# A change to a kernel

A Trainium2 kernel in Tile. Each change is traced through the code before it is run; then its result is given, and at the end why.

## The inputs

From the reference program:

~~~python
kernel_name = 'mk_conv_attn_hybrid_d2_conv_nchw256_99c4c0'
~~~

The reference program's inputs, by name, type and shape:

~~~text
x: float32 [2, 256, 48, 48]
L0_conv_Wq: float32 [256, 256]
L0_conv_bq: float32 [256]
L0_conv_Wk: float32 [256, 256]
L0_conv_bk: float32 [256]
L0_conv_Wv: float32 [256, 256]
L0_conv_bv: float32 [256]
L0_conv_Wp: float32 [64, 2]
L0_conv_bp: float32 [64]
L0_conv_Wfc: float32 [2304, 256]
L0_conv_w1: float32 [256, 1, 3, 3]
L0_conv_w2: float32 [256, 1, 3, 3]
L0_conv_rate1: float32 []
L0_conv_rate2: float32 []
L1_attn_W_in: float32 [1160, 256]
L1_attn_conv_w: float32 [640, 4]
L1_attn_conv_b: float32 [640]
L1_attn_dt_bias: float32 [8]
L1_attn_A_log: float32 [8]
L1_attn_Dp: float32 [8]
L1_attn_gnorm_w: float32 [512]
L1_attn_norm_w: float32 [256]
L1_attn_W_out: float32 [256, 512]
L1_ffn_Wg: float32 [256, 8]
L1_ffn_bg: float32 [8]
L1_ffn_W1: float32 [8, 256, 1024]
L1_ffn_b1: float32 [8, 1024]
L1_ffn_W2: float32 [8, 1024, 256]
L1_ffn_b2: float32 [8, 256]
~~~

## The kernel

This version passes the check below. Parts that the changes do not touch are left out, as marked.

~~~python
from contextlib import ExitStack
import numpy as np
import concourse.bass as bass
import concourse.tile as tile
from concourse import mybir
from concourse._compat import with_exitstack
F32 = mybir.dt.float32
I32 = mybir.dt.int32
AF = mybir.ActivationFunctionType
ALU = mybir.AluOpType
AX = mybir.AxisListType
P = 128
B, C, H, W = 2, 256, 48, 48
N = H * W
NH = C // P
HD = 64
PAD = 3
HP = H + 2 * PAD
QR, QC = 8, 16
KR, KC = QR + 2 * PAD, QC + 2 * PAD
# ... lines 21 to 27 stand in the diff
NM = CONV // P
ZH = DI // 2
ZG = ZH + SH
XBC = 2 * ZG
DPROJ = XBC + CONV
NJ = 3
TB = NJ * P
NBLK = N // TB
GRP = 6
E, HID = 8, 1024
NHC = HID // P
TR = 256
CAP = B * N
PART = CAP + TR
NT = 2 * B * N // TR + E - 1
NROWS = E * PART + (E - 1) * TR
XW = C + E + 1
WCOL = NH * HID + NHC * C + NHC + C + E
F32_EPS = float(np.finfo(np.float32).eps)
# ... lines 47 to 53 stand in the diff
    _n += _k
NVEC = _n
# ... lines 56 to 62 stand in the diff
NROW = _n
_CST = {}
_n = 0
for _name, _k in (
    ("ident", P), ("le", P), ("gt", P), ("group", P), ("amask", NKEY), ("rank", E),
    ("base", E), ("thr", CAP // TR), ("tri", E * E), ("tid", NT), ("part", 1),
):
    _CST[_name] = (_n, _n + _k)
    _n += _k
NCST = _n
def bcast(ap, axis, shape):
    return ap.unsqueeze(axis).to_broadcast(shape)
def together(*streams):
    streams = list(streams)
    while streams:
        for s in list(streams):
            if next(s, StopIteration) is StopIteration:
                streams.remove(s)
        yield
def interleave(*streams):
    for _ in together(*streams):
        pass
class Kernel:
    def __init__(self, ctx, tc, ins, out):
        self.ctx, self.tc, self.nc = ctx, tc, tc.nc
        self.ins, self.out = ins, out
    def pool(self, name, bufs, ctx=None, **kw):
        return (ctx or self.ctx).enter_context(self.tc.tile_pool(name=name, bufs=bufs, **kw))
    def bank(self):
        return self.ps.tile([P, 512], F32, tag="bank", name="bank")
    def banks(self):
        return self.ps2.tile([P, 2, 512], F32, tag="banks", name="banks")
    def setup(self):
        nc, ins = self.nc, self.ins
        self.ps = self.pool("ps", 4, space=bass.MemoryType.PSUM)
        self.ps2 = self.pool("ps2", 2, space=bass.MemoryType.PSUM)
        self.const = const = self.pool("const", 1)
        self.small = self.pool("small", 4)
        cst = const.tile([P, NCST], F32, name="cst")
        nc.sync.dma_start(cst, ins["cst"])
        vec = const.tile([P, NVEC], F32, name="vec")
        nc.sync.dma_start(vec, ins["vec"])
        row = const.tile([P, NROW], F32, name="row")
        nc.sync.dma_start(row, ins["row"].to_broadcast([P, NROW]))
        self.c = {k: cst[:, a:b] for k, (a, b) in _CST.items()}
# ... lines 108 to 111 left out
        nc.vector.memset(self.half, -0.5)
        self.ones = const.tile([P, P], F32, name="ones")
        nc.vector.memset(self.ones, 1.0)
    def rsqrt(self, out, in_, eps, scale=1.0):
        nc = self.nc
        k = in_.shape[-1]
        t = self.small.tile([P, k], F32, tag=f"rs{k}", name="rs")
        nc.vector.tensor_scalar(t, in_, scale, eps, ALU.mult, ALU.add)
        nc.gpsimd.tensor_tensor(out, t, self.half[:, :k], ALU.pow)
    def layer0(self, ctx):
# ... lines 122 to 152 stand in the diff
        st = self.small.tile([P, 6, 6], F32, tag="gst", name="gst")
        for i in range(6):
            nc.vector.bn_stats(st[:, i, :], x[:, i * 384 : (i + 1) * 384])
        mv = self.small.tile([P, 2], F32, tag="gmv", name="gmv")
        nc.vector.bn_aggr(mv, st)
        ps = self.bank()
        nc.tensor.matmul(ps[:, 0:1], lhsT=self.c["group"], rhs=mv[:, 0:1], start=True, stop=True)
        mean = self.small.tile([P, 1], F32, tag="gmean", name="gmean")
        nc.vector.tensor_copy(mean, ps[:, 0:1])
        d = self.small.tile([P, 1], F32, tag="gd", name="gd")
        nc.vector.tensor_sub(d, mv[:, 0:1], mean)
        vd = self.small.tile([P, 1], F32, tag="gvd", name="gvd")
        nc.vector.scalar_tensor_tensor(vd, d, d, mv[:, 1:2], ALU.mult, ALU.add)
        ps = self.bank()
# ... lines 167 to 173 stand in the diff
        )
        mid = slice(PAD, PAD + H)
        for j in range(PAD):
            nc.gpsimd.tensor_copy(xp[:, mid, j : j + 1], xp[:, mid, 2 * PAD - j : 2 * PAD - j + 1])
            lo, hi = PAD + W + j, PAD + W - 2 - j
            nc.gpsimd.tensor_copy(xp[:, mid, lo : lo + 1], xp[:, mid, hi : hi + 1])
# ... lines 180 to 308 stand in the diff
                for i, (kr, nr) in enumerate(KCH):
                    nk = nr * KC
                    nc.tensor.matmul(
                        po[j * HD : (j + 1) * HD, :P], lhsT=val[:nk, i, a * HD : (a + 1) * HD], rhs=pt[:nk, j, i, :],
# ... lines 313 to 319 stand in the diff
        win = wts.tile([P, NH, DPROJ], F32, name="win")
        nc.sync.dma_start(win, ins["W_in"].rearrange("(h p) o -> p h o", p=P))
        wout = wts.tile([P, DI // P, C + E], F32, name="wout")
        nc.sync.dma_start(wout[:, :, :C], ins["W_out"].rearrange("(h p) o -> p h o", p=P))
        na = wts.tile([P, SH], F32, name="na")
        nc.scalar.activation(na, r["A_log"], AF.Exp)
        nc.vector.tensor_scalar(na, na, -1.0, None, ALU.mult)
        sw = wts.tile([P, E], F32, name="sw")
        self.l1 = dict(win=win, wout=wout, na=na, sw=sw)
    def scale_weights(self):
        nc, l1, v = self.nc, self.l1, self.v
        wg = [l1["win"][:, k, ZG + ZH : XBC] for k in range(NH)]
        ps = self.bank()
        for k in range(NH):
            nc.tensor.matmul(ps[:, :E], lhsT=self.ones, rhs=wg[k], start=k == 0, stop=k == NH - 1)
        nc.vector.tensor_copy(l1["sw"], ps[:, :E])
# ... lines 336 to 342 stand in the diff
            ps = self.bank()
            for k in range(NH):
                nc.tensor.transpose(ps[:, k * P : (k + 1) * P], w[:, k * P : (k + 1) * P], self.ident)
            nc.scalar.copy(turned, self.halves(ps[:, :C]))
            ps = self.bank()
            for k in range(NH):
                nc.tensor.matmul(ps[:, :E], lhsT=turned[:, k, :], rhs=wg[k], start=k == 0, stop=k == NH - 1)
            nc.vector.tensor_copy(l1["wout"][:, m, C:], ps[:, :E])
    def transposes(self, out, pieces, engine=None):
        nc = self.nc
        ps = self.bank()
        n = 0
        for piece in pieces:
            k = piece.shape[0]
            nc.tensor.transpose(ps[: piece.shape[-1], n : n + k], piece, self.ident[:k, :k])
            n += k
        (engine or nc.scalar.copy)(out, ps[:, :n])
    def halves(self, ap):
        return ap.rearrange("p (k q) -> p k q", k=NH)
    def residual(self, c):
        b, j = divmod(c, NBLK * NJ)
# ... lines 364 to 367 left out
    def mamba(self, ctx):
        self.m = self.pool("m", 2, ctx)
        self.blocks, self.chunks = {}, {}
        nblk, nchunk = B * NBLK, B * NBLK * NJ
# ... lines 372 to 376 left out
        gate = iter(())
        for step in range(-NJ * 2, nchunk + 4):
            for p in reversed(range(len(front))):
                k, r = divmod(step + len(front) - 1 - p, NJ)
                if r == 0 and 0 <= k < nblk:
                    front[p](k)
                    next(gate, None)
            for stage, lag in stages:
                c = step - lag
                if 0 <= c < nchunk:
                    if stage == self.out_stage and c in starts:
                        self.group = dict(first=c, n=groups[starts.index(c)])
                    stage(c)
                next(gate, None)
            done = step - 3
            if done in starts[1:] or done == nchunk:
                for _ in gate:
                    pass
                gate = self.gate(self.group)
        for _ in gate:
            pass
    def norms(self, k):
        nc, small = self.nc, self.small
        b, blk = divmod(k, NBLK)
        t = self.m.tile([P, NJ, C], F32, tag="t", name="t", bufs=2)
        st = small.tile([P, NJ, 6], F32, tag="lst", name="lst")
        mv = small.tile([P, NJ, 2], F32, tag="lmv", name="lmv")
        for j in range(NJ):
            cols = slice(blk * TB + j * P, blk * TB + (j + 1) * P)
            self.transposes(t[:, j, :], [self.x[b][:, h, cols] for h in range(NH)])
# ... lines 407 to 416 left out
        nc.vector.tensor_scalar(rs1, rs, 1.0, None, ALU.add)
# ... lines 418 to 431 left out
        nc.vector.tensor_tensor(msw, bcast(mean, 2, [P, NJ, E]), bcast(self.l1["sw"], 1, [P, NJ, E]), ALU.mult)
        self.blocks[k] = dict(t=t, kap=kap, msw=msw)
    def project_0(self, k):
        nc, block = self.nc, self.blocks[k]
        t = block.pop("t")
# ... lines 437 to 439 left out
        else:
            nc.vector.tensor_copy(xn[:, :, 0:3], self.blocks[k - 1]["xn"][:, :, TB:])
# ... lines 442 to 444 left out
        block["bc"] = self.m.tile([P, TB], F32, tag="bc", name="bc", bufs=3)
        for m in range(2):
            self.convolve(block, m)
    def project_1(self, k):
        nc, block = self.nc, self.blocks[k]
# ... lines 450 to 454 left out
        ct = block["ct"] = self.m.tile([DS, TB], F32, tag="ct", name="ct", bufs=3)
        nc.sync.dma_start(ct, bc[DS:P, :])
    def convolve(self, block, m):
        nc = self.nc
        xn, win = block["xn"], self.l1["win"]
        ps = self.bank()
        self.project(ps[:, : TB + 3], lambda k: win[:, k, XBC + m * P : XBC + (m + 1) * P], lambda k: xn[:, k, :])
        wc = self.v["conv_w"][:, 4 * m : 4 * m + 4]
        out = block["xc"][:, m, :] if m < NM - 1 else block["bc"]
        nc.scalar.activation(
            out, ps[:, 3 : TB + 3], AF.Identity, bias=self.v["conv_b"][:, m : m + 1], scale=wc[:, 3:4]
        )
        for i in range(3):
            nc.vector.scalar_tensor_tensor(out, ps[:, i : i + TB], wc[:, i : i + 1], out, ALU.mult, ALU.add)
    def gates(self, block, j):
        nc = self.nc
        xn, win = block["xn"], self.l1["win"]
        cols = slice(3 + j * P, 3 + (j + 1) * P)
        ps = self.banks()
        for h in range(2):
            self.project(
                ps[:, h, :ZG], lambda k: xn[:, k, cols], lambda k: win[:, k, h * ZG : (h + 1) * ZG]
            )
        z = block["z", j] = self.m.tile([P, DI], F32, tag="z", name="z", bufs=7)
        nc.scalar.activation(z.rearrange("p (h q) -> p h q", h=2), ps[:, :, :ZH], AF.Silu)
        if j == 0:
            block["dt"] = self.small.tile([P, NJ, SH], F32, tag="dt", name="dt")
            block["gp"] = self.small.tile([P, NJ, E], F32, tag="gp", name="gp")
        nc.vector.tensor_tensor(block["dt"][:, j, :], ps[:, 0, ZH:ZG], self.r["dt_bias"], ALU.add)
        nc.vector.scalar_tensor_tensor(
            block["gp"][:, j, :], ps[:, 1, ZH:ZG], block["kap"][:, j : j + 1], block["msw"][:, j, :],
            ALU.mult, ALU.add,
        )
    def gates_0(self, k):
        for j in range(2):
            self.gates(self.blocks[k], j)
    def gates_1(self, k):
        nc, block = self.nc, self.blocks[k]
# ... lines 493 to 495 left out
        a = block["a"] = self.small.tile([P, NJ, SH], F32, tag="a", name="a")
        nc.vector.tensor_tensor(a, dt, bcast(self.l1["na"], 1, [P, NJ, SH]), ALU.mult)
    def sums(self, k):
        nc, small, block = self.nc, self.small, self.blocks[k]
        n = NJ * SH
        a = block["a"].rearrange("p j s -> p (j s)")
        ps = self.bank()
# ... lines 503 to 505 left out
        ex = block["ex"] = small.tile([P, 2, NJ, SH], F32, tag="ex", name="ex")
        nc.scalar.activation(ex.rearrange("p i j s -> p (i j s)"), ps[:, : 2 * n], AF.Exp)
        et = block["et"] = small.tile([DS, NJ, SH], F32, tag="et", name="et")
        nc.scalar.activation(et.rearrange("p j s -> p (j s)"), ps[:DS, 2 * n : 3 * n], AF.Exp)
    def softplus(self, x):
        nc, small = self.nc, self.small
        e, w, c = (small.tile([P, NJ, SH], F32, tag=f"sp{k}", name=f"sp{k}") for k in range(3))
        nc.vector.tensor_scalar(e, x, -1.0, None, ALU.mult)
        nc.vector.tensor_tensor(e, e, x, ALU.min)
        nc.scalar.activation(e, e, AF.Exp)
# ... lines 516 to 525 left out
    def token_stage(self, c):
        nc, hp = self.nc, self.hp
        block, j = self.blocks[c // NJ], c % NJ
        cols = slice(j * P, (j + 1) * P)
# ... lines 530 to 549 left out
        nc.gpsimd.tensor_tensor(hp(y), hp(xt), bcast(self.r["Dp"], 2, wide), ALU.mult)
    def decay_stage(self, c):
        nc, ch = self.nc, self.chunks[c]
        block, cols, al = ch["block"], ch["cols"], ch.pop("al")
# ... lines 554 to 568 left out
        block, j, y = ch["block"], ch["j"], ch["y"]
# ... lines 570 to 584 left out
    def y_stage(self, c):
        nc, ch = self.nc, self.chunks[c]
        mt, xd, y = ch.pop("mt"), ch.pop("xd"), ch["y"]
        py = self.bank()
        for s in range(SH):
            cols = slice(s * HD, (s + 1) * HD)
            nc.tensor.matmul(py[:, cols], lhsT=mt[:, s, :], rhs=xd[:, cols], start=True, stop=True)
        nc.vector.tensor_add(y, py, y)
        nc.gpsimd.tensor_mul(y, y, ch["block"]["z", ch["j"]])
        sq = self.m.tile([P, DI], F32, tag="sq", name="sq", bufs=1)
        ss = self.small.tile([P, 1], F32, tag="ss", name="ss")
        nc.scalar.activation(sq, y, AF.Square, accum_out=ss)
# ... lines 597 to 607 left out
        block, yt, rg = ch["block"], ch["yt"], ch["rg"]
# ... lines 609 to 612 left out
        ps = self.bank()
# ... lines 614 to 626 left out
    def gate(self, group):
        nc, small = self.nc, self.small
        n, first = group["n"], group["first"]
        shape = [P, n, E]
# ... lines 631 to 641 left out
        nc.vector.tensor_tensor(lg, lg, bcast(self.r["bg"], 1, shape), ALU.add)
# ... lines 643 to 654 left out
        def first_max(name, x):
            top, oh, pick = new(f"top{name}"), new(f"oh{name}", E), new(f"pick{name}")
# ... lines 657 to 672 left out
        ps = self.bank()
        flat = cnt.rearrange("p j e -> p (j e)")
        nc.tensor.matmul(ps[:, 0 : n * E], lhsT=self.c["le"], rhs=flat, start=True, stop=True)
        nc.tensor.matmul(ps[:, n * E : 2 * n * E], lhsT=self.ones, rhs=flat, start=True, stop=True)
        nc.vector.tensor_scalar(sm, e, 1.0, None, ALU.add)
        nc.vector.reciprocal(sm, sm)
        nc.vector.tensor_tensor(w, oh2, bcast(e, 2, shape), ALU.mult)
        nc.vector.tensor_add(w, oh1, w)
        nc.vector.tensor_tensor(u2[:, :n, C : C + E], w, bcast(sm, 2, shape), ALU.mult)
        yield
        place = new("place", E)
        for i in range(n):
            nc.vector.tensor_add(place[:, i, :], ps[:, i * E : (i + 1) * E], self.taken)
            nc.vector.tensor_add(self.taken, ps[:, (n + i) * E : (n + i + 1) * E], self.taken)
            if i == 2:
                yield
        rowf, rows = new("rowf", 2), new("rows", 2, dtype=I32)
        for k, oh in enumerate((oh1, oh2)):
            nc.vector.tensor_tensor(oh, oh, place, ALU.mult)
            nc.vector.tensor_reduce(rowf[:, :, k], oh, AX.X, ALU.add)
        nc.vector.tensor_copy(rows, rowf)
        for i in range(n):
            for k in range(2):
                put = nc.gpsimd.indirect_dma_start(
                    self.xs, bass.IndirectOffsetOnAxis(ap=rows[:, i, k : k + 1], axis=0), u2[:, i, :], None
                )
                self.tc.declare_no_dep(put.ins, group="rows", reason="every row of the table is written once")
                self.tc.add_to_no_dep_group("rows", put.ins)
            yield
    def plan(self):
        nc, small = self.nc, self.small
        n, k, tri, tid = P, CAP // TR, self.c["tri"], self.c["tid"]
        rows = small.tile([n, E], F32, tag="prows", name="prows", bufs=1)
        nc.vector.tensor_sub(rows, self.taken, self.c["base"])
        full = small.tile([n, E, k], F32, tag="pfull", name="pfull", bufs=1)
        nc.vector.tensor_tensor(full, bcast(rows, 2, [n, E, k]), bcast(self.c["thr"], 1, [n, E, k]), ALU.is_gt)
        tiles = small.tile([n, E], F32, tag="ptiles", name="ptiles", bufs=1)
        nc.vector.tensor_reduce(tiles, full, AX.X, ALU.add)
        nc.vector.tensor_scalar(tiles, tiles, 1.0, None, ALU.max)
        sums = small.tile([n, E, E], F32, tag="psums", name="psums", bufs=1)
        nc.vector.tensor_tensor(sums, bcast(tiles, 1, [n, E, E]), tri.rearrange("p (a b) -> p a b", a=E), ALU.mult)
        end = small.tile([n, E], F32, tag="pend", name="pend", bufs=1)
        nc.vector.tensor_reduce(end, sums, AX.X, ALU.add)
        shape = [n, NT, E]
        done = small.tile(shape, F32, tag="pdone", name="pdone", bufs=1)
        nc.vector.tensor_tensor(done, bcast(tid, 2, shape), bcast(end, 1, shape), ALU.is_ge)
        which = small.tile([n, NT], F32, tag="pwhich", name="pwhich", bufs=1)
        nc.vector.tensor_reduce(which, done, AX.X, ALU.add)
        nc.vector.tensor_tensor(done, done, bcast(end, 1, shape), ALU.mult)
        begin = small.tile([n, NT], F32, tag="pbegin", name="pbegin", bufs=1)
# ... lines 723 to 725 left out
        nc.vector.scalar_tensor_tensor(begin, which, float(PART), begin, ALU.mult, ALU.add)
        nc.vector.tensor_scalar(which, which, float(E - 1), float(P), ALU.min, ALU.mult)
        where = small.tile([n, 2, NT], I32, tag="pwhere", name="pwhere", bufs=1)
        ends = small.tile([n, E], I32, tag="pends", name="pends", bufs=1)
        nc.vector.tensor_scalar(ends, self.taken, 1.0, None, ALU.add)
        nc.vector.tensor_copy(where[:, 0, :], begin)
        nc.vector.tensor_copy(where[:, 1, :], which)
        return where, ends
    def value(self, ap, engines, most):
        loads, v = self.nc.values_load_multi_w_load_instructions(
            ap, engines, min_val=0, max_val=most, bass_reorder=False,
            skip_runtime_bounds_check_because="plan() computes it from counts that sum to 2 B N",
# ... lines 738 to 741 left out
    def expert_rows(self, rows):
        return rows.rearrange("(j p) c -> p j c", p=P)
    def experts(self, ctx):
        nc, ins = self.nc, self.ins
        hp = self.pool("eh", 2, ctx)
        ew = self.pool("ew", 2, ctx)
        where, ends = self.plan()
        sp = [mybir.EngineType.SP]
        shape = [P, TR // P, E]
        fetched, turned, hidden = {}, {}, {}
        def fill(e):
            row = self.value(ends[0:1, e : e + 1], sp, NROWS - TR)
            put = self.tc.keep_in_program_order(
                nc.sync.dma_start(
                    self.expert_rows(self.xs[bass.ds(row, TR), :]), bcast(self.none, 1, [P, TR // P, XW])
                )
            )
            self.tc.declare_no_dep(put.ins, group="fill", reason="every part of the table has its own")
            self.tc.add_to_no_dep_group("fill", put.ins)
        def fetch(i):
            x = hp.tile([P, TR // P, XW], F32, tag="ex", name="ex", bufs=3)
# ... lines 763 to 766 left out
            row = self.value(where[0:1, 0, i : i + 1], sp, NROWS - TR)
            part = self.value(where[0:1, 1, i : i + 1], sp, (E - 1) * P)
            nc.sync.dma_start(x, self.expert_rows(self.xs[bass.ds(row, TR), :]))
            wt = ew.tile([P, WCOL], F32, tag="wt", name="wt")
            self.tc.keep_in_program_order(nc.sync.dma_start(wt, ins["We"][bass.ds(part, P), :]))
            fetched[i] = x, wt
        def turn(i):
            x, wt = fetched[i]
            xt = hp.tile([P, NH, TR], F32, tag="ext", name="ext")
            self.transposes(
                xt.rearrange("p k q -> p (k q)"),
                [x[:, j, k * P : (k + 1) * P] for k in range(NH) for j in range(TR // P)], nc.vector.tensor_copy,
            )
            own = hp.tile(shape, F32, tag="own", name="own")
            nc.vector.tensor_tensor(own, x[:, :, C : C + E], bcast(wt[:, WCOL - E :], 1, shape), ALU.mult)
            weight = hp.tile([P, TR // P], F32, tag="weight", name="weight")
            nc.vector.tensor_reduce(weight, own, AX.X, ALU.add)
            turned[i] = xt, weight
        def up(i):
            xt, wt = turned[i][0], fetched[i][1]
            w1 = wt[:, : NH * HID].rearrange("p (k o) -> p k o", k=NH)
            b1 = wt[:, WCOL - C - NHC - E : WCOL - C - E]
            hid = hidden[i] = hp.tile([P, NHC, TR], F32, tag="hid", name="hid")
            for c in range(NHC):
                ps = self.bank()
                for k in range(NH):
                    nc.tensor.matmul(
                        ps[:, :TR], lhsT=w1[:, k, c * P : (c + 1) * P], rhs=xt[:, k, :],
                        start=k == 0, stop=k == NH - 1,
                    )
                nc.scalar.activation(hid[:, c, :], ps[:, :TR], AF.Gelu, bias=b1[:, c : c + 1])
        def down(i):
            (x, wt), weight, hid = fetched.pop(i), turned.pop(i)[1], hidden.pop(i)
            w2 = wt[:, NH * HID : NH * HID + NHC * C].rearrange("p (k o) -> p k o", k=NHC)
            b2 = wt[:, WCOL - C - E : WCOL - E]
            y = hp.tile([P, TR // P, C], F32, tag="ey", name="ey")
            for j in range(TR // P):
                po = self.ps2.tile([P, 2, 512], F32, tag="banks", name="po")[:, 0, :C]
                for c in range(NHC):
                    nc.tensor.matmul(
                        po, lhsT=hid[:, c, j * P : (j + 1) * P], rhs=w2[:, c, :], start=c == 0, stop=c == NHC - 1
                    )
                nc.vector.tensor_add(y[:, j, :], po, b2)
                nc.vector.tensor_scalar(y[:, j, :], y[:, j, :], weight[:, j : j + 1], None, ALU.mult)
                token = x[:, j, XW - 1 :].bitcast(I32)
                nc.gpsimd.indirect_dma_start(
                    self.acc, bass.IndirectOffsetOnAxis(ap=token, axis=0), y[:, j, :], None, compute_op=ALU.add
# ... lines 814 to 816 left out
        turn(0)
# ... lines 818 to 820 left out
        for i in range(NT):
            up(i)
            if i + 1 < NT:
                turn(i + 1)
# ... lines 825 to 827 left out
        blocks = []
        for g in range(B * NBLK):
            t = hp.tile([P, NJ, C], F32, tag="t", name="t", bufs=B * NBLK)
            nc.sync.dma_start(t, self.acc[g * TB : (g + 1) * TB, :].rearrange("(j p) c -> p j c", p=P))
            blocks.append(t)
        for g, t in enumerate(blocks):
            b, blk = divmod(g, NBLK)
            for k in range(NH):
                o = hp.tile([P, TB], F32, tag="o", name="o", bufs=6)
                self.transposes(
                    o, [t[:, j, k * P : (k + 1) * P] for j in range(NJ)], (nc.scalar.copy, nc.vector.tensor_copy)[k]
                )
                nc.sync.dma_start(self.out[b, k * P : (k + 1) * P, blk * TB : (blk + 1) * TB], o)
    def run(self):
        nc = self.nc
        self.setup()
        xpool = self.pool("x", 1)
        self.x = [xpool.tile([P, NH, N], F32, name=f"x{b}") for b in range(B)]
        for b in range(B):
            for h in range(NH):
# ... lines 848 to 853 stand in the diff
        nc.sync.dma_start(self.acc[B * N :, :], self.none[:, :C])
        nc.vector.tensor_scalar(self.none[:, XW - 1 :].bitcast(I32), self.c["part"], float(B * N), None, ALU.add)
        for i in range(E - 1):
            rows = self.xs[E * PART + i * TR : E * PART + (i + 1) * TR, :]
            nc.sync.dma_start(self.expert_rows(rows), bcast(self.none, 1, [P, TR // P, XW]))
        with ExitStack() as l0:
            self.layer0(l0)
        up = self.pool("route", 1)
        self.taken = up.tile([P, E], F32, name="taken")
        nc.vector.tensor_copy(self.taken, self.c["base"])
        self.first_weights = self.pool("ew0", 1).tile([P, WCOL], F32, name="wt")
        nc.sync.dma_start(self.first_weights, self.ins["We"][0:P, :])
# ... lines 866 to 868 left out
            self.experts(ffn)
@with_exitstack
def tile_kernel(ctx, tc, ins, out):
    Kernel(ctx, tc, ins, out).run()
def _constants():
    i = np.arange(P)
    le = (i[:, None] <= i[None, :]).astype(np.float32)
    group = np.where(i[:, None] // 8 == i[None, :] // 8, np.float32(1 / 8), np.float32(0)).astype(np.float32)
    q, key = np.arange(QR * QC), np.arange(NKEY)
# ... lines 878 to 884 stand in the diff
             "base": np.tile(np.arange(E, dtype=np.float32) * PART - 1, (P, 1)),
             "thr": np.tile(np.arange(CAP // TR, dtype=np.float32) * TR, (P, 1)),
             "tri": np.tile(np.tril(np.ones((E, E), np.float32)).reshape(1, -1), (P, 1)),
             "part": np.arange(P, dtype=np.float32)[:, None],
# ... lines 889 to 897 stand in the diff
    at = lambda k: i["L1_attn_" + k]
    ff = lambda k: i["L1_ffn_" + k]
# ... lines 900 to 906 stand in the diff
    rows = lambda a: a.reshape(E, -1, P, a.shape[-1]).transpose(0, 2, 1, 3).reshape(E, P, -1)
    experts = np.concatenate(
        [rows(ff("W1")), rows(ff("W2")), ff("b1").reshape(E, NHC, P).transpose(0, 2, 1),
# ... lines 910 to 916 stand in the diff
    z, xbc, dt = w[:, :DI], w[:, DI : DI + CONV], w[:, DI + CONV :]
    w_in = np.concatenate([z[:, :ZH], dt, z[:, ZH:], ff("Wg"), xbc], axis=1)
# ... lines 919 to 925 stand in the diff
        "row": np.concatenate([row[k] for k in _ROW])[None, :],
        **_constants(),
    }
    return {k: np.ascontiguousarray(a) for k, a in out.items()}
def kernel(**inputs):
    import concourse.bacc as bacc
    from concourse.bass_utils import run_bass_kernel_spmd
    arrays = _arrays(inputs)
    nc = bacc.Bacc("TRN2", target_bir_lowering=False, num_devices=1)
    ins = {
        k: nc.dram_tensor(f"in_{k}", a.shape, mybir.dt.from_np(a.dtype), kind="ExternalInput").ap()
        for k, a in arrays.items()
    }
    out = nc.dram_tensor("out", (B, C, N), F32, kind="ExternalOutput").ap()
    with tile.TileContext(nc) as tc:
        tile_kernel(tc, ins, out)
    r = run_bass_kernel_spmd(nc, [{f"in_{k}": a for k, a in arrays.items()}], core_ids=[0])
    return r.results[0]["out"].reshape(B, C, H, W)
~~~

## The check

Each version is built for the chip and then run in the instruction-level simulator with its race detector on. The run must end, and the outputs must be finite and agree with the reference within bounds. A version can fail by a data race, a semaphore race, a deadlock, NaN or inf, wrong values, a read of memory that it has not written, or a refusal by the build. The simulator fills memory that was never written with NaN and refuses most reads of bytes that still belong to an earlier tile. Tile gives a tile its slot at its first write; tiles of one tag take their slots in the order in which the code first writes them, while other ready work may be reordered; a deadlock over slots is found when the kernel is built.

## Change 1, to the kernel above

~~~diff
--- before.py
+++ after.py
@@ -21,7 +21,10 @@
 NKEY = KR * KC
 KCH = ((0, 5), (5, 5), (10, 4))
 NRB, NCB = H // QR, W // QC
-NATT = 3
+NBQ = NRB * NCB
+KG = 9
+VR = 18
+CR = 24
 NEG = -3.0e38
 DI, DS, SH = 512, 64, 8
 CONV = DI + 2 * DS
@@ -47,7 +50,7 @@
 _VEC = {}
 _n = 0
 for _name, _k in (
-    ("bq", NH), ("bk", NH), ("bp", 1), ("w1", NH * 9), ("w2", NH * 9), ("norm_w", NH),
+    ("bq", NH), ("bk", NH), ("bv", NH), ("bp", 1), ("w1", NH * 9), ("w2", NH * 9), ("norm_w", NH),
     ("gnorm_w", DI // P), ("conv_w", NM * 4), ("conv_b", NM),
 ):
     _VEC[_name] = (_n, _n + _k)
@@ -56,7 +59,7 @@
 _ROW = {}
 _n = 0
 for _name, _k in (
-    ("bv", C), ("dt_bias", SH), ("A_log", SH), ("Dp", SH), ("bg", E), ("rate1", 1), ("rate2", 1),
+    ("dt_bias", SH), ("A_log", SH), ("Dp", SH), ("bg", E), ("rate1", 1), ("rate2", 1),
 ):
     _ROW[_name] = (_n, _n + _k)
     _n += _k
@@ -122,31 +125,77 @@
         nc, ins, v, r = self.nc, self.ins, self.v, self.r
         wts = self.pool("l0w", 1, ctx)
         self.xpp = self.pool("xpp", 1, ctx)
-        self.att = self.pool("att", NATT, ctx)
+        self.att = self.pool("att", 3, ctx)
         w = {}
         for k in ("Wq", "Wk", "Wv"):
             w[k] = wts.tile([P, NH, C], F32, name=k)
             nc.scalar.dma_start(w[k], ins[k].rearrange("(h p) o -> p h o", p=P))
-        wp = wts.tile([2, P], F32, name="wp")
+        wp = wts.tile([1, 2, P], F32, name="wp")
         nc.scalar.dma_start(wp, ins["Wp"])
-        pos = self.xpp.tile([2, HP, HP], F32, tag="kp0", name="pos")
-        nc.scalar.dma_start(pos, ins["pos"].rearrange("a (r c) -> a r c", r=HP))
+        pos = wts.tile([1, 2, HP], F32, name="pos")
+        nc.scalar.dma_start(pos, ins["pos"])
         bq8 = wts.tile([P, NH], F32, name="bq8")
-        nc.vector.tensor_scalar(bq8, v["bq"], HD ** -0.5, None, ALU.mult)
+        nc.vector.tensor_scalar(bq8, v["bq"], -(HD ** -0.5), None, ALU.mult)
         bkp = wts.tile([P, NH], F32, name="bkp")
         nc.vector.tensor_scalar(bkp, v["bk"], v["bp"], None, ALU.add)
         w2r = wts.tile([P, NH * 9], F32, name="w2r")
         nc.vector.tensor_scalar(w2r, v["w2"], r["rate2"], None, ALU.mult)
-        pe = wts.tile([P, HP, HP], F32, name="pe")
-        for g in range(6):
-            ps = self.bank()
-            nc.tensor.matmul(ps[:, : 9 * HP], lhsT=wp, rhs=pos[:, 9 * g : 9 * g + 9, :], start=True, stop=True)
-            nc.scalar.copy(pe[:, 9 * g : 9 * g + 9, :], ps[:, : 9 * HP].rearrange("p (r c) -> p r c", r=9))
-        self.l0 = dict(w, bq8=bq8, bkp=bkp, w2r=w2r, pe=pe)
+        bv1 = wts.tile([P, NH], F32, name="bv1")
+        nc.vector.tensor_scalar(bv1, v["bv"], r["rate1"], None, ALU.mult)
+        nc.gpsimd.tensor_scalar(w["Wv"], w["Wv"], r["rate1"], None, ALU.mult)
+        pcol = wts.tile([P, HP], F32, name="pcol")
+        ps = self.bank()
+        nc.tensor.matmul(ps[:, :HP], lhsT=wp[:, 0, :], rhs=pos[:, 0, :], start=True, stop=True)
+        nc.vector.tensor_copy(pcol, ps[:, :HP])
+        self.l0 = dict(w, bq8=bq8, bkp=bkp, w2r=w2r, bv1=bv1, pcol=pcol, wp=wp, pos=pos)
+        self.kp = [self.xpp.tile([P, HP, HP], F32, name=f"kp{h}") for h in range(NH)]
+        self.xp, self.q, self.att_blocks = {}, {}, {}
+        self.copied = [0] * B
+        nblk = B * NBQ
+        late = {}
         for b in range(B):
-            self.layer0_image(b)
+            at = b * NBQ
             if b == 0:
-                self.scale_weights()
+                self.group_norm(b, 0)
+                self.group_norm(b, 1)
+                for g in range(2):
+                    self.keys(b, g)
+                self.queries(b, 0)
+                pairs = [[0, 1, 2, 3]] + [[2 * n + 4, 2 * n + 5] for n in range(4)]
+                for n, some in enumerate(pairs):
+                    late.setdefault(n, []).extend((self.values, b, p) for p in some)
+            else:
+                for h in range(NH):
+                    late.setdefault(at - 15 + h, []).append((self.group_norm, b, h))
+                for p in range(12):
+                    late.setdefault(at - 12 + p, []).append((self.values, b, p))
+                for g in range(2):
+                    late.setdefault(at - 8 + 3 * g, []).append((self.keys, b, g))
+                late.setdefault(at - 2, []).append((self.queries, b, 0))
+            for rb in range(1, NRB):
+                late.setdefault(at + NCB * rb - 2, []).append((self.queries, b, rb))
+                if rb < NRB - 1:
+                    late.setdefault(at + NCB * rb - 1 - NCB * (rb > 0), []).append((self.keys, b, rb + 1))
+        late.setdefault(8, []).append((self.scale_weights,))
+        convs = {}
+        for step in range(nblk + 3):
+            b, i = divmod(step, NBQ)
+            if b < B and i == 0:
+                conv = convs[b] = self.conv_steps(b)
+            ops = iter(range(4 if step < nblk else 0))
+            def tap():
+                if next(ops, None) is not None:
+                    next(conv, None)
+            for stage, lag in ((self.mix, 3), (self.turn, 2), (self.weigh, 1), (self.score, 0)):
+                if 0 <= step - lag < nblk:
+                    stage(step - lag, tap)
+            for what, *args in late.pop(step, ()):
+                what(*args)
+            for _ in range(4):
+                tap()
+            if i == NBQ - 1:
+                for _ in conv:
+                    pass
     def group_norm(self, b, h):
         nc = self.nc
         x = self.x[b][:, h, :]
@@ -167,7 +216,7 @@
         nc.tensor.matmul(ps[:, 0:1], lhsT=self.c["group"], rhs=vd, start=True, stop=True)
         rstd = self.small.tile([P, 1], F32, tag="grstd", name="grstd")
         self.rsqrt(rstd, ps[:, 0:1], 1e-5)
-        xp = self.xpp.tile([P, HP, HP], F32, tag=f"xp{h}", name=f"xp{h}")
+        xp = self.xpp.tile([P, HP, HP], F32, tag=f"xp{h}", name=f"xp{h}", bufs=2)
         nc.vector.tensor_scalar(
             xp[:, PAD : PAD + H, PAD : PAD + W], x.rearrange("p (r c) -> p r c", r=H),
             mean, rstd, ALU.subtract, ALU.mult,
@@ -180,129 +229,154 @@
         for j in range(PAD):
             nc.gpsimd.tensor_copy(xp[:, j, :], xp[:, 2 * PAD - j, :])
             nc.gpsimd.tensor_copy(xp[:, PAD + H + j, :], xp[:, PAD + H - 2 - j, :])
-        return xp
-    def conv_steps(self, b, xp):
+        self.xp[b, h] = xp
+    def conv_steps(self, b):
         nc = self.nc
         def taps(o, i, w, off, first):
-            for k in sorted(range(9), key=lambda k: k != 4):
-                di, dj = k // 3 - 1, k % 3 - 1
-                r0, r1 = max(0, -di), min(H, H - di)
-                c0, c1 = max(0, -dj), min(W, W - dj)
-                src = i[:, off + r0 + di : off + r1 + di, off + c0 + dj : off + c1 + dj]
-                dst = o[:, r0:r1, c0:c1]
-                if first and k == 4:
-                    nc.vector.tensor_scalar(dst, src, w[:, k : k + 1], None, ALU.mult)
-                else:
-                    nc.vector.scalar_tensor_tensor(dst, src, w[:, k : k + 1], dst, ALU.mult, ALU.add)
-                if k not in (0, 4):
+            for top in range(0, H, CR):
+                for k in sorted(range(9), key=lambda k: k != 4):
+                    di, dj = k // 3 - 1, k % 3 - 1
+                    r0, r1 = max(top, -di), min(top + CR, H - di)
+                    c0, c1 = max(0, -dj), min(W, W - dj)
+                    src = i[:, off + r0 + di : off + r1 + di, off + c0 + dj : off + c1 + dj]
+                    dst = o[:, r0:r1, c0:c1]
+                    if first and k == 4:
+                        nc.vector.tensor_scalar(dst, src, w[:, k : k + 1], None, ALU.mult)
+                    else:
+                        nc.vector.scalar_tensor_tensor(dst, src, w[:, k : k + 1], dst, ALU.mult, ALU.add)
                     yield
+                if first:
+                    nc.scalar.activation(o[:, top : top + CR, :], o[:, top : top + CR, :], AF.Relu)
         for h in range(NH):
             cols = slice(9 * h, 9 * h + 9)
             hid = self.att.tile([P, H, W], F32, tag="hid", name="hid", bufs=1)
-            yield from taps(hid, xp[h], self.v["w1"][:, cols], PAD, True)
-            nc.scalar.activation(hid, hid, AF.Relu)
+            yield from taps(hid, self.xp[b, h], self.v["w1"][:, cols], PAD, True)
             x = self.x[b][:, h, :].rearrange("p (r c) -> p r c", r=H)
             yield from taps(x, hid, self.l0["w2r"][:, cols], 0, False)
-    def layer0_image(self, b):
+    def queries(self, b, rb):
         nc, l0 = self.nc, self.l0
-        xp = [self.group_norm(b, h) for h in range(NH)]
-        q, kp = [], []
+        q = self.q[b, rb] = self.att.tile([P, NH, NCB, QR * QC], F32, tag="q", name="q", bufs=2)
+        rows = slice(PAD + rb * QR, PAD + (rb + 1) * QR)
         for h in range(NH):
-            qh = self.xpp.tile([P, NRB, NCB, QR * QC], F32, tag=f"q{h}", name=f"q{h}")
-            for rb in range(NRB):
-                ps = self.bank()
-                rows = slice(PAD + rb * QR, PAD + (rb + 1) * QR)
-                for k in range(NH):
-                    nc.tensor.matmul(
-                        ps[:, : QR * W], lhsT=l0["Wq"][:, k, h * P : (h + 1) * P],
-                        rhs=xp[k][:, rows, PAD : PAD + W], start=k == 0, stop=k == NH - 1,
-                    )
-                for cb in range(NCB):
-                    nc.scalar.activation(
-                        qh[:, rb, cb, :].rearrange("p (r c) -> p r c", r=QR),
-                        ps[:, : QR * W].rearrange("p (r c) -> p r c", r=QR)[:, :, cb * QC : (cb + 1) * QC],
-                        AF.Identity, bias=l0["bq8"][:, h : h + 1], scale=HD ** -0.5,
-                    )
-            q.append(qh)
-            kh = self.xpp.tile([P, HP, HP], F32, tag=f"kp{h}", name=f"kp{h}")
-            for g in range(6):
-                ps = self.bank()
-                for k in range(NH):
-                    nc.tensor.matmul(
-                        ps[:, : 9 * HP], lhsT=l0["Wk"][:, k, h * P : (h + 1) * P],
-                        rhs=xp[k][:, 9 * g : 9 * g + 9, :], start=k == 0, stop=k == NH - 1,
-                    )
-                nc.vector.scalar_tensor_tensor(
-                    kh[:, 9 * g : 9 * g + 9, :].rearrange("p r c -> p (r c)"), ps[:, : 9 * HP],
-                    l0["bkp"][:, h : h + 1],
-                    l0["pe"][:, 9 * g : 9 * g + 9, :].rearrange("p r c -> p (r c)"), ALU.add, ALU.add,
-                )
-            kp.append(kh)
-        def blocks(first):
-            for i in range(first, NRB * NCB, NATT):
-                yield from self.attend(b, i // NCB, i % NCB, xp, q, kp)
-        interleave(*[blocks(i) for i in range(NATT)], self.conv_steps(b, xp))
-    def attend(self, b, rb, cb, xp, q, kp):
-        nc, l0, att = self.nc, self.l0, self.att
-        r0, c0 = rb * QR, cb * QC
-        win = att.tile([P, NH, NKEY], F32, tag="win", name="win")
-        for k in range(NH):
-            nc.gpsimd.tensor_copy(
-                win[:, k, :].rearrange("p (r c) -> p r c", r=KR), xp[k][:, r0 : r0 + KR, c0 : c0 + KC]
-            )
-        val = att.tile([P, len(KCH), C], F32, tag="val", name="val")
-        for i, (kr, nr) in enumerate(KCH):
             ps = self.bank()
-            nk = nr * KC
             for k in range(NH):
                 nc.tensor.matmul(
-                    ps[:nk, :C], lhsT=win[:, k, kr * KC : (kr + nr) * KC], rhs=l0["Wv"][:, k, :],
+                    ps[:, : QR * W], lhsT=l0["Wq"][:, k, h * P : (h + 1) * P],
+                    rhs=self.xp[b, k][:, rows, PAD : PAD + W], start=k == 0, stop=k == NH - 1,
+                )
+            for cb in range(NCB):
+                nc.scalar.activation(
+                    q[:, h, cb, :].rearrange("p (r c) -> p r c", r=QR),
+                    ps[:, : QR * W].rearrange("p (r c) -> p r c", r=QR)[:, :, cb * QC : (cb + 1) * QC],
+                    AF.Identity, bias=l0["bq8"][:, h : h + 1], scale=-(HD ** -0.5),
+                )
+    def keys(self, b, g):
+        nc, l0 = self.nc, self.l0
+        rows = slice(KG * g, KG * (g + 1))
+        shape = [P, KG, HP]
+        for h in range(NH):
+            ps = self.bank()
+            for k in range(NH):
+                nc.tensor.matmul(
+                    ps[:, : KG * HP], lhsT=l0["Wk"][:, k, h * P : (h + 1) * P], rhs=self.xp[b, k][:, rows, :],
+                    start=k == 0, stop=False,
+                )
+            nc.tensor.matmul(
+                ps[:, : KG * HP], lhsT=l0["wp"][:, 1, :], rhs=bcast(l0["pos"][:, 1, rows], 2, [1, KG, HP]),
+                start=False, stop=True,
+            )
+            nc.vector.scalar_tensor_tensor(
+                self.kp[h][:, rows, :], ps[:, : KG * HP].rearrange("p (r c) -> p r c", r=KG),
+                l0["bkp"][:, h : h + 1], bcast(l0["pcol"], 1, shape), ALU.add, ALU.add,
+            )
+    def values(self, b, pair):
+        nc, npos, p0 = self.nc, HP * HP, 2 * P * pair
+        flat = [self.xp[b, h].rearrange("p r c -> p (r c)") for h in range(NH)]
+        raster = self.vraster[b]
+        parts = [(p, min(P, npos - p)) for p in range(p0, min(p0 + 2 * P, npos), P)]
+        ps = self.bank()
+        for i, (p, n) in enumerate(parts):
+            for k in range(NH):
+                nc.tensor.matmul(
+                    ps[:n, i * C : (i + 1) * C], lhsT=flat[k][:, p : p + n], rhs=self.l0["Wv"][:, k, :],
                     start=k == 0, stop=k == NH - 1,
                 )
-            nc.vector.tensor_tensor(val[:nk, i, :], ps[:nk, :C], self.r["bv"][:nk, :], ALU.add)
-        prob = att.tile([P, 4, NKEY], F32, tag="prob", name="prob")
+        out = self.att.tile([P, 2, C], F32, tag="vout", name="vout", bufs=2)
+        if len(parts) == 2 and parts[1][1] == P:
+            nc.scalar.copy(out.rearrange("p i c -> p (i c)"), ps)
+            nc.sync.dma_start(raster[p0 : p0 + 2 * P, :].rearrange("(i p) c -> p i c", p=P), out)
+        else:
+            for i, (p, n) in enumerate(parts):
+                nc.scalar.copy(out[:n, i, :], ps[:n, i * C : (i + 1) * C])
+                nc.sync.dma_start(raster[p : p + n, :], out[:n, i, :])
+        while self.copied[b] < HP and (self.copied[b] + VR) * HP <= p0 + 2 * P:
+            rows = slice(self.copied[b], self.copied[b] + VR)
+            for cb in range(NCB):
+                nc.sync.dma_start(
+                    self.vtab[b, cb].rearrange("(r c) d -> r c d", c=KC)[rows],
+                    raster.rearrange("(r c) d -> r c d", c=HP)[rows, cb * QC : cb * QC + KC, :],
+                )
+            self.copied[b] += VR
+    def score(self, c, tap):
+        nc = self.nc
+        b, i = divmod(c, NBQ)
+        rb, cb = divmod(i, NCB)
+        r0, c0 = rb * QR, cb * QC
+        prob = self.att.tile([P, 4, NKEY], F32, tag="prob", name="prob")
         top = self.small.tile([P, 4], F32, tag="top", name="top")
         for h in range(NH):
             ps = self.banks()
             for j in range(2):
                 rows = slice(j * HD, (j + 1) * HD)
                 nc.tensor.matmul(
-                    ps[:, j, :NKEY], lhsT=q[h][rows, rb, cb, :], rhs=kp[h][rows, r0 : r0 + KR, c0 : c0 + KC],
-                    start=True, stop=True,
+                    ps[:, j, :NKEY], lhsT=self.q[b, rb][rows, h, cb, :],
+                    rhs=self.kp[h][rows, r0 : r0 + KR, c0 : c0 + KC], start=True, stop=True,
                 )
             for j in range(2):
                 a = 2 * h + j
                 nc.vector.tensor_tensor_reduce(
-                    prob[:, a, :], ps[:, j, :NKEY], self.c["amask"], 1.0, NEG, ALU.add, ALU.max, top[:, a : a + 1]
+                    prob[:, a, :], ps[:, j, :NKEY], self.c["amask"], 1.0, -NEG, ALU.add, ALU.min, top[:, a : a + 1]
                 )
-        yield
-        ntop = self.small.tile([P, 4], F32, tag="ntop", name="ntop")
-        nc.vector.tensor_scalar(ntop, top, -1.0, None, ALU.mult)
+            tap()
+        self.att_blocks[c] = dict(prob=prob, top=top, b=b, rb=rb, cb=cb)
+    def weigh(self, c, tap):
+        nc, block = self.nc, self.att_blocks[c]
+        prob, top = block["prob"], block["top"]
         den = self.small.tile([P, 4], F32, tag="den", name="den")
         for a in range(4):
             nc.scalar.activation(
-                prob[:, a, :], prob[:, a, :], AF.Exp, bias=ntop[:, a : a + 1], accum_out=den[:, a : a + 1]
+                prob[:, a, :], prob[:, a, :], AF.Exp, bias=top[:, a : a + 1], scale=-1.0,
+                accum_out=den[:, a : a + 1],
             )
         rden = self.small.tile([P, 4], F32, tag="rden", name="rden")
         nc.vector.reciprocal(rden, den)
-        nc.vector.tensor_scalar(rden, rden, self.r["rate1"], None, ALU.mult)
         for a in range(4):
-            nc.vector.tensor_scalar(prob[:, a, :], prob[:, a, :], rden[:, a : a + 1], None, ALU.mult)
-        yield
+            nc.scalar.mul(prob[:, a, :], prob[:, a, :], rden[:, a : a + 1])
+        val = block["val"] = self.att.tile([P, len(KCH), C], F32, tag="val", name="val")
+        for i, (kr, nr) in enumerate(KCH):
+            nk, first = nr * KC, (block["rb"] * QR + kr) * KC
+            nc.sync.dma_start(val[:nk, i, :], self.vtab[block["b"], block["cb"], first : first + nk, :])
+    def turn(self, c, tap):
+        nc, block = self.nc, self.att_blocks[c]
+        prob = block.pop("prob")
+        full, last = KCH[0][1] * KC, KCH[-1][1] * KC
         for h in range(NH):
-            pt = att.tile([P, 2, len(KCH), P], F32, tag="pt", name="pt")
-            ps, last = self.banks(), KCH[-1][1] * KC
+            pt = block["pt", h] = self.att.tile([P, 2, len(KCH), P], F32, tag="pt", name="pt", bufs=4)
+            ps = self.banks()
             for i, (kr, nr) in enumerate(KCH):
                 for j in range(2):
                     nc.tensor.transpose(
                         ps[: nr * KC, j, i * P : (i + 1) * P], prob[:, 2 * h + j, kr * KC : (kr + nr) * KC], self.ident
                     )
-            full = KCH[0][1] * KC
             nc.scalar.copy(
                 pt[:full, :, :2, :].rearrange("p j i q -> p j (i q)"), ps[:full, :, : 2 * P],
             )
             nc.scalar.copy(pt[:last, :, 2, :], ps[:last, :, 2 * P : 3 * P])
-            yield
+    def mix(self, c, tap):
+        nc, block = self.nc, self.att_blocks.pop(c)
+        val, b, r0, c0 = block["val"], block["b"], block["rb"] * QR, block["cb"] * QC
+        for h in range(NH):
+            pt = block["pt", h]
             po = self.bank()
             for j in range(2):
                 a = 2 * h + j
@@ -313,7 +387,10 @@
                         start=i == 0, stop=i == len(KCH) - 1,
                     )
             x = self.x[b][:, h, :].rearrange("p (r c) -> p r c", r=H)[:, r0 : r0 + QR, c0 : c0 + QC]
-            nc.vector.tensor_tensor(x, po[:, :P].rearrange("p (r c) -> p r c", r=QR), x, ALU.add)
+            nc.vector.scalar_tensor_tensor(
+                x, po[:, :P].rearrange("p (r c) -> p r c", r=QR), self.l0["bv1"][:, h : h + 1], x, ALU.add, ALU.add
+            )
+            tap()
     def mamba_weights(self):
         nc, ins, r = self.nc, self.ins, self.r
         wts = self.pool("l1w", 1)
@@ -336,7 +413,7 @@
         for k in range(NH):
             for w in (l1["win"][:, k, : ZG + ZH], l1["win"][:, k, XBC:]):
                 nc.gpsimd.tensor_scalar(w, w, v["norm_w"][:, k : k + 1], None, ALU.mult)
-        turned = self.att.tile([P, NH, P], F32, tag="win", name="turned")
+        turned = self.att.tile([P, NH, P], F32, tag="turned", name="turned", bufs=1)
         for m in range(DI // P):
             w = l1["wout"][:, m, :C]
             nc.gpsimd.tensor_scalar(w, w, v["gnorm_w"][:, m : m + 1], None, ALU.mult)
@@ -848,6 +925,8 @@
                 nc.sync.dma_start(self.x[b][:, h, :], self.ins["x"][b, h * P : (h + 1) * P, :])
         self.mamba_weights()
         self.xs = nc.dram_tensor("xs", (NROWS, XW), F32).ap()
+        self.vraster = nc.dram_tensor("vraster", (B, HP * HP, C), F32).ap()
+        self.vtab = nc.dram_tensor("vtab", (B, NCB, HP * KC, C), F32).ap()
         self.acc = nc.dram_tensor("acc", (B * N + P, C), F32).ap()
         self.none = self.const.tile([P, XW], F32, name="none")
         nc.gpsimd.memset(self.none, 0.0)
@@ -878,7 +957,7 @@
     dr = key[None, :] // KC - q[:, None] // QC
     dc = key[None, :] % KC - q[:, None] % QC
     near = (dr >= 0) & (dr <= 2 * PAD) & (dc >= 0) & (dc <= 2 * PAD)
-    amask = np.where(near, np.float32(0), np.float32(NEG))
+    amask = np.where(near, np.float32(0), np.float32(-NEG))
     rank = np.tile(np.arange(E, 0, -1, dtype=np.float32), (P, 1))
     parts = {"ident": np.eye(P, dtype=np.float32), "le": le, "gt": np.ascontiguousarray(1 - le), "group": group,
              "amask": amask, "rank": rank,
@@ -889,9 +968,8 @@
              "tid": np.tile(np.arange(NT, dtype=np.float32), (P, 1))}
     cst = np.concatenate([parts[k] for k in _CST], axis=1).astype(np.float32)
     lin = np.linspace(-1.0, 1.0, W, dtype=np.float32)
-    loc = np.stack([np.tile(lin[None, :], (H, 1)), np.tile(lin[:, None], (1, W))])
-    pos = np.pad(loc, ((0, 0), (PAD, PAD), (PAD, PAD)), mode="reflect").reshape(2, HP * HP)
-    return {"cst": cst, "pos": np.ascontiguousarray(pos)}
+    pos = np.stack([np.pad(lin, PAD, mode="reflect")] * 2)[None]
+    return {"cst": cst, "pos": pos}
 def _arrays(i):
     i = {k: np.asarray(a) for k, a in i.items()}
     l0 = lambda k: i["L0_conv_" + k]
@@ -900,7 +978,7 @@
     cols = lambda a: a.reshape(-1, P).T
     taps = lambda a, k: a.reshape(-1, P, k).transpose(1, 0, 2).reshape(P, -1)
     vec = {
-        "bq": cols(l0("bq")), "bk": cols(l0("bk")), "bp": cols(np.tile(l0("bp"), 2)),
+        "bq": cols(l0("bq")), "bk": cols(l0("bk")), "bv": cols(l0("bv")), "bp": cols(np.tile(l0("bp"), 2)),
         "w1": taps(l0("w1"), 9), "w2": taps(l0("w2"), 9), "norm_w": cols(at("norm_w")),
         "gnorm_w": cols(at("gnorm_w")), "conv_w": taps(at("conv_w"), 4), "conv_b": cols(at("conv_b")),
     }
@@ -910,7 +988,7 @@
          np.broadcast_to(ff("b2")[:, None, :], (E, P, C)),
          np.broadcast_to(np.eye(E, dtype=np.float32)[:, None, :], (E, P, E))], axis=2)
     row = {
-        "bv": l0("bv"), "dt_bias": at("dt_bias"), "A_log": at("A_log"), "Dp": at("Dp"), "bg": ff("bg"),
+        "dt_bias": at("dt_bias"), "A_log": at("A_log"), "Dp": at("Dp"), "bg": ff("bg"),
         "rate1": l0("rate1").reshape(1), "rate2": l0("rate2").reshape(1),
     }
     w = at("W_in").T
@@ -919,7 +997,7 @@
     out = {
         "x": i["x"].reshape(B, C, N),
         "Wq": l0("Wq").T, "Wk": l0("Wk").T, "Wv": l0("Wv").T,
-        "Wp": np.tile(l0("Wp").T, (1, 2)),
+        "Wp": np.tile(l0("Wp").T, (1, 2))[None],
         "W_in": w_in, "W_out": at("W_out").T,
         "We": experts.reshape(E * P, WCOL),
         "vec": np.concatenate([vec[k] for k in _VEC], axis=1),
~~~

### Trace

1. Hunks in order.
- Constants: NATT goes; NBQ = NRB*NCB, KG = 9, VR = 18, CR = 24 come.
- `_VEC`/`_ROW`: `bv` moves from row to column form.
- `layer0`: `wp` becomes [1,2,P], `pos` [1,2,HP], new `bv1`, `pcol`; `pe` goes; `self.kp` is a pair of persistent [P,54,54] tiles; a dict `late` schedules work per step.
- `group_norm`: `xp{h}` gets bufs=2 and is stored in `self.xp`.
- `conv_steps`: the taps run in row halves of 24.
- `queries`, `keys`, `values` and `score`/`weigh`/`turn`/`mix` replace `layer0_image` and `attend`; tags q, vout, val, prob, pt, hid; DRAM `vraster`, `vtab`.
- `scale_weights`: tag `turned`. Host: `amask` sign flipped, `pos` one-dimensional, `Wp` reshaped.

2. Numbers: H = W = 48, HP = 54, QR = 8, QC = 16, so NRB = 6, NCB = 3, NBQ = 18; KR = 14, KC = 22, NKEY = 308; B = 2, nblk = 36; the step loop covers 0 to 38.

3. Sign change. `queries` scales by -(HD**-0.5) with bias `bq8` also negated, so the scores are negated. The mask is +3e38 outside the window, the reduction is `ALU.min` from 3e38, and `Exp` uses `scale=-1.0, bias=top`. The argument is min - s', at most 0 for the permitted keys and about -3e38 for the masked ones. The sum 3e38 + s' stays below the fp32 maximum. This is consistent with the old maximum form.

4. Value bias and rate. `Wv` is multiplied by rate1 and `bv1` = bv*rate1 is added after the mix. Probabilities sum to 1, so rate1*(PV + bv) is kept. `values` reads `Wv` after the GpSimd write in program order, and Tile tracks that dependency.

5. Position term. `pcol` is Wp row 0 times the column positions; the matmul in `keys` adds Wp row 1 times the row position, with `bcast(l0["pos"][:, 1, rows], 2, [1, KG, HP])`. Both operands start at partition 0 with K = 1. Output is 9*54 = 486 columns, under the 512 of a bank. The k = 0 matmul carries start, the others do not, and nothing else opens a group in that bank between them. The math matches channel order (columns first, rows second) of the old `loc`.

6. `values` puts two 256-column groups into one bank. Could the second start destroy the first? As the Trainium skill states of PSUM, start clears bits and not data, over the bank; the first group has already finished its two matmuls, so its data stays. The tail: 54*54 = 2916 = 11*256 + 100, so pair 11 has one part of 100 rows and takes the else branch.

7. `vtab` timing. Image 0 runs pairs 0 to 3 at step 0. After pair 3, p0 + 256 = 1024 >= 18*54 = 972, so rows 0 to 17 are copied. `weigh(0)` at step 1 reads rows 0 to 13: present. Block 3 (rb 1) is weighed at step 4, and needs rows 8 to 21; pairs 6 and 7 ran at step 2, 2048 >= 1944, so rows to 35 are present. Pair 11 at step 4 completes rows to 53. The loads come after their writers in code order.

8. Does every key row have a writer before `score` reads it? `self.kp` is created once, and only `keys(b, g)` writes it, rows 9g to 9g+8. For b = 0, before the loop: `for g in range(2): self.keys(b, g)`, rows 0 to 17. The rest come from
`late.setdefault(at + NCB * rb - 1 - NCB * (rb > 0), []).append((self.keys, b, rb + 1))`
inside `for rb in range(1, NRB)`. There rb > 0 always, so the key is at + 3*rb - 4.
With at = 0: rb = 1 gives -1 for group 2; rb = 2 gives 2 for group 3; rb = 3 gives 5 for group 4; rb = 4 gives 8 for group 5; rb = 5 is skipped.

9. Is the entry at -1 ever run? `late` is read only by `late.pop(step, ())` in `for step in range(nblk + 3)`, whose first step is 0. No line flushes leftover entries. So `keys(0, 2)` never runs, and rows 18 to 26 of both `kp` tiles hold nothing for image 0.

10. First reader. At step 3, `score(3)` has b = 0, i = 3, rb = 1, r0 = 8, and its matmul takes `self.kp[h][rows, r0 : r0 + KR, c0 : c0 + KC]`, rows 8 to 21. Rows 18 to 21 are unwritten. `score` at steps 0 to 2 reads rows 0 to 13 only, which are good. Steps 6 to 8 (rows 16 to 29) and 9 to 11 (rows 24 to 37) also hit the hole. Rows 18 to 26 get their first write from `keys(1, 2)` at 18 - 1 = 17, after these reads in code order, so a reordering scheduler must keep that write behind the reads. `kp` is written at rows 0 to 17 first, so it has its slot and no slot wait stands in the way. The pool `xpp` opens after the setup pools, none of which has been released, so those bytes have never been written by an earlier tile in the printed code.

11. Image 1, for comparison: `group_norm` at 3 and 4, values at 6 to 17, keys 0 and 1 at 10 and 13, queries at 16, keys 2 at 17, 3 at 20, 4 at 23, 5 at 26. Rows 0 to 8 overwritten at step 10 are past image 0's reads (rb 3 starts at row 24). Complete; only image 0 loses a group.

12. Other places. `xp` with bufs=2 holds both images without a third allocation. `q` with bufs=2: queries(0,2) at step 4 takes the slot of rb 0, last scored at step 2. `pt` bufs=4: two per block, `mix` one step behind `turn`, and `mix` precedes `turn` within a step. Conv: every step from 0 to 17 has up to four taps, leftovers drained at i = 17. Space: about 11.7 KiB of `pe` and 7.2 KiB of `win` go, against 23 KiB for the second `xp` pair and small tags, less 18 KiB of old `q`; growth is small.

13. Weighing. The dropped `keys(0, 2)` is fixed by host arithmetic, independent of schedule, and nothing ahead of it appears to be refused by the build. The matmul of `score(3)` should be met reading never-written key rows; NaN scores would only be the consequence. The forecast is a read of unwritten memory.

Verdict before the run: it reads memory that it has not written, or goes out of bounds (chance of passing: 3 in 100).

### Result

The version read memory that it had not written, or went out of bounds.

~~~text
RuntimeError: Attempt to read data for sbuf tensor kp0_140 (id: 28) accessed memory that's partially uninitialized
~~~

## Trying a fix

Step 9 found it: `kp0_140` is the first `kp` tile, and its uninitialized part is rows 18 to 26, because `keys(0, 2)` is filed under step -1. `(rb > 1)` must supply a step from 0 to 2, before `score(3)`.

~~~diff
--- before.py
+++ after.py
@@ -176,5 +176,5 @@
                 late.setdefault(at + NCB * rb - 2, []).append((self.queries, b, rb))
                 if rb < NRB - 1:
-                    late.setdefault(at + NCB * rb - 1 - NCB * (rb > 0), []).append((self.keys, b, rb + 1))
+                    late.setdefault(at + NCB * rb - 1 - NCB * (rb > 1), []).append((self.keys, b, rb + 1))
         late.setdefault(8, []).append((self.scale_weights,))
         convs = {}
~~~

Group 2 now runs at step 2 for image 0 and step 20 for image 1, one step before the first readers `score(3)` and `score(21)`; groups 3 to 5 keep their steps 2, 5, 8 and 20, 23, 26. No tile grows. Image 0's last score is at step 17, so the later overwrite is safe. What remains is a second fault hidden behind the stopped run, in the value table or the convolution; the printed counts show none. Chance of passing: 88 in 100.

The patched version passed the check.

The pass confirms the reading of step 9 for the check; the patched version was not run on a chip. The message names no rows: in code order rows 36 to 53 are unwritten at `score(3)` too, but groups 4 and 5 fill them before their first readers, and only rows 18 to 26 have no writer for image 0. The patch cures the fault, since `keys(0, 2)` now runs. It gives up the early slot of `keys(1, 2)`, which moves from step 17 to step 20 beside `keys(1, 3)`. No printed line tests that `late` is empty after the loop, so another negative key would again be dropped without a message.

## Why change 1 failed

The rule is the check's own: the simulator refuses most reads of memory that was never written, here that of the matmul in `score`. Before the change, `layer0_image` projected all six key groups with `for g in range(6)` before any block was scored, so no key row could miss its writer. A chip would be harmed too (not run): nine key rows would hold no projection of image 0, and several of its blocks would score leftover bytes.

The trace in hindsight. Steps 8 to 10 decided it, and they hold, as does the image 1 schedule in step 11 for the failing version.

Step 12 is false in one figure: "about 11.7 KiB of `pe`" is 54*54*4 = 11,664 bytes, about 11.4 KiB. Its sum also gives no figure for the new `q`, 2 * 3,072 bytes, for `vout`, 2 * 2,048 bytes, or for the fourth `pt` slot, 3,072 bytes. Nothing depended on it.

The patched version, which differs from the failing one in this one line, settles the doubts about the sign change, the two groups per bank and the `vtab` timing for the check; no chip run shows them.

To carry over. When straight-line work is moved into a dictionary keyed by step, evaluate the key of every entry, the first and last trips of each image above all, and check that it lies within the range of steps that the loop pops. Then match every row range to a writer that runs before its first reader.
